# A change to a kernel

A Trainium2 kernel in raw Bass. Each change is traced through the code before it is run; then its result is given, and at the end why.

## The inputs

From the reference program:

~~~python
kernel_name = 'mk_decoder_preln_d4_seqx_r8_1fc3be'
~~~

The reference program's inputs, by name, type and shape:

~~~text
x: float32 [4, 256, 256]
ctx_1024: float32 [4, 256, 128]
fside_BxS2xS2_0: float32 [4, 256, 256]
fside_BxSx2_0: float32 [4, 256, 2]
L0_attn_norm_w: float32 [256]
L0_attn_in_proj_w: float32 [6448, 256]
L0_attn_conv_w: float32 [3072, 4]
L0_attn_conv_b: float32 [3072]
L0_attn_dt_bias: float32 [48]
L0_attn_A_log: float32 [48]
L0_attn_D_param: float32 [48]
L0_attn_inner_norm_w: float32 [3072]
L0_attn_out_proj_w: float32 [256, 3072]
L0_attn_conv_state: float32 [1, 3072, 3]
L0_attn_ssm_state: float32 [1, 48, 128, 64]
L0_xattn_Wq: float32 [128, 128]
L0_xattn_bq: float32 [128]
L0_xattn_Wk: float32 [128, 128]
L0_xattn_bk: float32 [128]
L0_ffn_gate_w: float32 [256, 64]
L0_ffn_gate_proj: float32 [64, 256, 96]
L0_ffn_up_proj: float32 [64, 256, 96]
L0_ffn_down_proj: float32 [64, 96, 256]
L1_attn_Wq: float32 [256, 256]
L1_attn_bq: float32 [256]
L1_attn_Wk: float32 [256, 256]
L1_attn_bk: float32 [256]
L1_attn_Wv: float32 [256, 256]
L1_attn_bv: float32 [256]
L1_attn_Wo: float32 [256, 256]
L1_attn_bo: float32 [256]
L1_xattn_in_proj_w: float32 [256, 128]
L1_xattn_conv_w: float32 [256, 4]
L1_xattn_conv_b: float32 [256]
L1_xattn_x_proj_w: float32 [40, 256]
L1_xattn_dt_proj_w: float32 [256, 8]
L1_xattn_dt_proj_b: float32 [256]
L1_xattn_A_log: float32 [256, 16]
L1_xattn_D: float32 [256]
L1_ffn_weight: float32 [256, 256]
L1_ffn_bias: float32 [256]
L2_attn_Wq: float32 [256, 256]
L2_attn_Wk: float32 [64, 256]
L2_attn_Wv: float32 [64, 256]
L2_attn_Wo: float32 [256, 256]
L2_ffn_w_r: float32 [256]
L2_ffn_b_r: float32 []
L2_ffn_w1: float32 [256, 1024]
L2_ffn_b1: float32 [1024]
L2_ffn_w2: float32 [1024, 256]
L2_ffn_b2: float32 [256]
L3_attn_W_in: float32 [8224, 256]
L3_attn_W_out: float32 [256, 2048]
L3_attn_gamma: float32 [2048]
L3_attn_beta: float32 [2048]
L3_attn_D: float32 [32, 64]
L3_xattn_Wq: float32 [256, 256]
L3_xattn_Wkv: float32 [128, 512]
L3_xattn_Wout: float32 [256, 256]
L3_xattn_bout: float32 [256]
L3_ffn_wg: float32 [256, 8]
L3_ffn_w1: float32 [8, 128, 256]
L3_ffn_w2: float32 [8, 256, 128]
~~~

## The kernel

This version passes the check below. Parts that the changes do not touch are left out, as marked.

~~~python
from contextlib import ExitStack
import numpy as np
import concourse.bass as bass
from concourse import mybir
F32 = mybir.dt.float32
BF16 = mybir.dt.bfloat16
ALU = mybir.AluOpType
ACT = mybir.ActivationFunctionType
AX = mybir.AxisListType.X
P = 128
B = 4
S = 256
D = 256
KT = D // P
ST = S // P
NT = B * ST
CTX = 128
LN_EPS = 1e-5
NEG = -1e30
# ... lines 20 to 38 stand in the diff
    def sbuf(self, name, shape, dtype=F32):
        return self.stack.enter_context(self.nc.sbuf_tensor(f"{self.name}_{name}", shape, dtype))
# ... lines 41 to 54 stand in the diff
        count[0] += 1
        instruction.then_inc(sem, 1)
        engine.wait_ge(sem, count[0])
        return instruction
    return link
def newton_rsqrt(nc, link, y, v, t):
    link(nc.vector.tensor_tensor(t, y, y, ALU.mult))
    link(nc.vector.tensor_tensor(t, t, v, ALU.mult))
    link(nc.vector.tensor_scalar(t, t, -0.5, 1.5, ALU.mult, ALU.add))
    link(nc.vector.tensor_tensor(y, y, t, ALU.mult))
def normalize_rms(nc, g, loads, late, residual):
    res, xn, xT = g["res"], g["xn"], g["xT"]
    H = NT // 2
    with Stage(nc, f"ln{g['stage']}") as st:
        stats = st.sbuf("stats", [P, NT, 6])
        mv = st.sbuf("mv", [P, NT, 2])
        var = st.sbuf("var", [P, 2, NT])
        logv = st.sbuf("logv", [P, 2, NT])
        y = st.sbuf("y", [P, 2, 2, NT])
        w = st.sbuf("w", [P, 2, NT])
        norm_w = st.sbuf("norm_w", [P, KT])
        pt = st.psum("pt", [P, B, KT, 512])
        (loaded, v_chain, var_ready, log_done, root, xn_ready, transposed) = st.sem(
            "loaded", "v_chain", "var_ready", "log_done", "root", "xn_ready", "transposed")
        with st.block() as block:
            @block.sync
            def _(sp):
                sp.dma_start(norm_w[:, :], g["in"]["norm_w"]).then_inc(loaded, 16)
                for to, of, sem in late[:2]:
                    sp.dma_start(to, of).then_inc(sem, 16)
                for to, of in loads:
                    sp.dma_start(to, of).then_inc(loaded, 16)
                for to, of, sem in late[2:]:
                    sp.dma_start(to, of).then_inc(sem, 16)
                sp.wait_ge(loaded, 16 * (1 + len(loads)))
            @block.vector
            def _(dve):
                link = in_order(dve, v_chain)
                for h in range(2):
                    dve.wait_ge(g["x_in"][h], 16)
                    for t in range(h * H, (h + 1) * H):
                        last = nc.vector.bn_stats(stats[:, t, :], res[:, t, :])
                link(last)
                for t in range(NT):
                    last = nc.vector.bn_aggr(mv[:, t, :], stats[:, t, :])
                link(last)
                nc.vector.tensor_scalar(var[:, 0, :], mv[:, :, 1], LN_EPS, None, ALU.add).then_inc(var_ready, 1)
                for n in range(2):
                    dve.wait_ge(root, n + 1)
                    v, r = var[:, n, :], y[:, n, 0, :]
                    link(nc.vector.tensor_tensor(w[:, 0, :], v, r, ALU.mult))
                    link(nc.vector.scalar_tensor_tensor(out=w[:, 1, :], in0=w[:, 0, :], scalar=-0.5, in1=r,
                                                        op0=ALU.mult, op1=ALU.mult))
                    link(nc.vector.scalar_tensor_tensor(out=y[:, n, 1, :], in0=w[:, 1, :], scalar=1.5, in1=r,
                                                        op0=ALU.add, op1=ALU.mult))
                    if n == 0:
                        first = y[:, 0, 1, :]
                        link(nc.vector.tensor_tensor(w[:, 0, :], mv[:, :, 1], first, ALU.mult))
                        link(nc.vector.tensor_tensor(w[:, 1, :], w[:, 0, :], first, ALU.mult))
                        nc.vector.tensor_scalar(var[:, 1, :], w[:, 1, :], LN_EPS, None, ALU.add).then_inc(var_ready, 1)
                        nc.vector.scalar_tensor_tensor(out=residual[:, 1, :], in0=mv[:, :, 0], scalar=-1.0,
                                                       in1=first, op0=ALU.mult, op1=ALU.mult)
                        nc.vector.tensor_scalar(residual[:, 0, :], first, 1.0, None, ALU.add)
                    else:
                        link(nc.vector.tensor_tensor(y[:, 1, 0, :], y[:, 0, 1, :], y[:, 1, 1, :], ALU.mult))
                for t in range(NT):
                    nc.vector.tensor_scalar(xn[:, t, :], res[:, t, :], mv[:, t, 0:1], y[:, 1, 0, t:t + 1],
                                            ALU.subtract, ALU.mult).then_inc(xn_ready, 1)
                dve.wait_ge(loaded, 16 * (1 + len(loads)))
                for b in range(0, B, 2):
                    dve.wait_ge(transposed, b + 1)
                    for k in range(KT):
                        nc.vector.tensor_scalar(xT[:, k, b, :], pt[:, b, k, 0:S], norm_w[:, k:k + 1], None, ALU.mult)
            @block.scalar
            def _(act):
                nc.scalar.preload_act_table_set(EXP_LN)
                for n in range(2):
                    act.wait_ge(var_ready, n + 1)
                    nc.scalar.activation(logv[:, n, :], var[:, n, :], ACT.Ln).then_inc(log_done, 1)
                    act.wait_ge(log_done, n + 1)
# ... lines 135 to 157 left out
def normalize(nc, g, loads=(), early=None, ones_in=(), mix=None, ahead=0, fill=(0, 0, 0)):
# ... lines 159 to 161 left out
    with Stage(nc, f"ln{g['stage']}") as st:
# ... lines 163 to 323 left out
def mamba2(nc, g):
    I = g["in"]
    with Stage(nc, "l0w") as wst:
# ... lines 327 to 330 left out
        heads = wst.sbuf("heads", [L0_H, 2])
        residual = wst.sbuf("residual", [P, 2, NT])
        w_sems = [nc.alloc_semaphore(f"l0_w{c}", num=SEM_CHUNK + c) for c in range(len(L0_CHUNKS))]
# ... lines 334 to 339 left out
        normalize_rms(nc, g, [(heads[:, :], I["l0_heads"]), (chan[:, :, :], I["l0_chan"]),
# ... lines 341 to 343 left out
        mamba2_stream(nc, g, w_in, w_out, h0, chan, heads, w_sems, last_in, residual)
def mamba2_stream(nc, g, w_in, w_out, h0, chan, heads, w_sems, last_in, residual):
    res, xT, xn, ident, maskT = g["res"], g["xT"], g["xn"], g["ident"], g["maskT"]
    I = g["in"]
# ... lines 348 to 391 left out
    with Stage(nc, "l0") as st:
# ... lines 393 to 419 left out
        py = st.psum("py", [P, 512])
# ... lines 421 to 446 left out
        with st.block() as block:
# ... lines 448 to 616 left out
            def _(act):
                nc.scalar.activation(neg_a[:, :], heads[:, 1:2], ACT.Exp).then_inc(neg_exp, 1)
                for n in range(FIRST, END):
# ... lines 620 to 666 left out
                    if has(u):
# ... lines 668 to 673 left out
                        else:
# ... lines 675 to 677 left out
                            elif b >= 1:
# ... lines 679 to 713 left out
                    if b is not None:
                        if 3 in ks:
                            if b >= 1:
                                act.wait_ge(cum_done, b)
                            nc.scalar.activation(dt[:, 0, :], pt[0:L0_H, S:2 * S], ACT.Identity,
                                                 bias=heads[:, 0:1]).then_inc(pt_read, 1)
# ... lines 720 to 940 left out
    for _ in range(n):
# ... lines 942 to 946 left out
def mixture(nc, g):
    res, xT, I = g["res"], g["xT"], g["in"]
    TOK = B * S
    with Stage(nc, "moe") as wst:
# ... lines 951 to 956 left out
        loads = [nc.alloc_semaphore(f"moe_loaded{r}", num=SEM_MOE + r) for r in range(MOE_RING)]
        normalize(nc, g, [(gate[:, :, :], I["moe_gate"])])
        with Stage(nc, "moee") as st:
# ... lines 960 to 991 left out
            with st.block() as block:
# ... lines 993 to 1018 left out
                def _(pe):
# ... lines 1020 to 1025 left out
                    for i in range(U + LAG):
# ... lines 1027 to 1037 left out
                        if i >= LAG:
                            pe.wait_ge(h_done, i - LAG + 1)
                            for e in experts(i - LAG):
                                for q in range(4):
                                    if e >= 1:
                                        pe.wait_ge(o_read, 4 * (e - 1) + q + 1)
                                    elif q == 0:
# ... lines 1045 to 1164 left out
PIECES = 4
# ... lines 1166 to 1171 left out
def load_rows(queue, stack, slot, parts, at, u, HD, done, part=slice(0, 1), of=1):
    n, f = stack.shape[2] // of, parts.shape[2] // of
    for c in range(len(PAIRS)):
        queue.dma_start(
            stack[c:6 * HD:len(PAIRS), slot, part.start * n:part.stop * n, :].rearrange("d (f h) t -> d f (h t)", f=f),
            parts[PAIRS[c][at], u, part.start * f:part.stop * f, :, :].rearrange("f (d h) t -> d f (h t)", d=HD)
        ).then_inc(done, 16)
def project_heads(nc, g, name, items, v, stacks, qparts, kparts, HD, carried, tables_of=()):
# ... lines 1180 to 1183 left out
    heads, hd = vaug.shape[2], vaug.shape[3] - 1
    with Stage(nc, name) as st:
# ... lines 1186 to 1196 left out
        cleared, tables_in = st.sem("cleared", "tables_in")
        def srcs(src, k, cols):
            return src[:, k, cols] if src.shape[1] > 1 else src[:, 0, cols]
        with st.block() as block:
            @block.tensor
            def _(pe):
                for u in steps:
# ... lines 1204 to 1216 left out
                    if u < NT:
# ... lines 1218 to 1220 left out
                        for k in range(kts):
                            last = nc.tensor.matmul(pv[:, u % 2, 0:heads * hd], srcs(vsrc, k, slice(u * P, (u + 1) * P)),
# ... lines 1223 to 1225 left out
            def _(act):
                slots = [(stack, n) for n in range(stacks[0].shape[1]) for stack in stacks]
                def clear(stack, n):
                    flat = stack[:, n, :, :].rearrange("p h t -> p (h t)").bitcast(F32)
                    nc.scalar.activation(flat, g["ones"][:, 0:1].broadcast_to([P, flat.shape[1]]), ACT.Copy,
                                         scale=0.0).then_inc(cleared, 1)
                clear(*slots[0])
                clear(*slots[1])
                for u in steps:
# ... lines 1235 to 1248 left out
                    if u < NT and vb is None:
                        act.wait_ge(v_proj, u + 1)
                        nc.scalar.copy(vaug[:, u, :, 0:hd], pv[:, u % 2, 0:heads * hd].rearrange(
# ... lines 1252 to 1255 left out
            def _(pool):
                nc.gpsimd.memset(vaug[:, :, :, hd:hd + 1], 1.0)
                pool.wait_ge(cleared, 2)
# ... lines 1259 to 1267 left out
            def _(dve):
                link = in_order(dve, v_chain)
                def add_v(t):
                    dve.wait_ge(v_proj, t + 1)
                    nc.vector.tensor_tensor(
                        vaug[:, t, :, 0:hd], pv[:, t % 2, 0:heads * hd].rearrange("p (h d) -> p h d", d=hd),
# ... lines 1274 to 1335 left out
def carry(nc, st, name, at, units):
    sems = [nc.alloc_semaphore(f"{name}_{n}", num=SEM_CARRIED + (PIECES + 1) * at + i)
            for i, n in enumerate(("sent0", "sent1", "sent2", "sent3", "first_in"))]
    return {"pieces": st.sbuf("pieces", [P, PIECES, 3, HALF], BF16), "sent": sems[:PIECES], "first_in": sems[PIECES],
# ... lines 1340 to 1343 left out
def attend(nc, g, name, H, HD, NKV, causal, scale, qparts, kparts, stacks, vaug, w_out, b_out, carried):
# ... lines 1345 to 1353 left out
    HH, W = H // 2, 2 * B
# ... lines 1355 to 1357 left out
    with Stage(nc, name) as st:
# ... lines 1359 to 1400 left out
        with st.block() as block:
# ... lines 1402 to 1445 left out
            def _(pe):
# ... lines 1447 to 1499 left out
                def turn_max(w):
                    u, heads = w // 2, slice(w % 2 * HH, (w % 2 + 1) * HH)
# ... lines 1502 to 1504 left out
                    for t in range(ST):
                        last = nc.tensor.transpose(pE[0:HH, t * P:(t + 1) * P], negm[:, u % 2, t, heads], ident[:, :])
# ... lines 1507 to 1543 left out
            def _(act):
                for i in STEPS:
# ... lines 1546 to 1564 left out
                    if w is not None:
                        u, heads = w // 2, slice(w % 2 * HH, (w % 2 + 1) * HH)
                        act.wait_ge(m_split, w + 1)
                        for n in range(3):
                            act.dma_start(qs[KR + n:KR + n + 1, u % RING, heads, :], mparts[:, w % 2, n, :]
# ... lines 1570 to 1578 left out
            def _(dve):
# ... lines 1580 to 1585 left out
                def normalized(at):
                    u, q = at // NQ, at % NQ
                    dve.wait_ge(quad_turned, at + 1)
                    heads = pX[:, 0:ST * P].rearrange("p (t h d) -> p t h d", t=ST, h=4)
                    link(nc.vector.reciprocal(rden[:, at % 2, :, :], heads[:, :, :, HD]))
                    for t in range(ST):
                        last = nc.vector.tensor_tensor(
                            o[:, u % 2, t, 4 * q * HD:4 * (q + 1) * HD].rearrange("p (h d) -> p h d", h=4),
                            heads[:, t, :, 0:HD], rden[:, at % 2, t, :, None].broadcast_to([P, 4, HD]), ALU.mult)
# ... lines 1595 to 1632 left out
def causal_attention(nc, g):
    I, xT = g["in"], g["xT"]
    H, HD = 16, 16
    src = xT[:, :, :, :].rearrange("p k b s -> p k (b s)")
    with Stage(nc, "l1") as st:
# ... lines 1638 to 1650 left out
def rotary_attention(nc, g):
    I, xT = g["in"], g["xT"]
# ... lines 1653 to 1655 left out
    with Stage(nc, "l2") as st:
# ... lines 1657 to 1671 left out
def positional_cross(nc, g):
    I, xT = g["in"], g["xT"]
# ... lines 1674 to 1676 left out
    with Stage(nc, "l3x") as st:
# ... lines 1678 to 1686 left out
        with Stage(nc, "l3xr") as rt:
# ... lines 1688 to 1720 left out
def mamba1(nc, g):
    res, xT, I = g["res"], g["xT"], g["in"]
    with Stage(nc, "m1w") as wst:
# ... lines 1724 to 1737 left out
        with Stage(nc, "m1a") as st:
# ... lines 1739 to 1881 left out
        with Stage(nc, "m1b") as st:
# ... lines 1883 to 2007 left out
def ternary(nc, g):
    res, xT, I = g["res"], g["xT"], g["in"]
    with Stage(nc, "l1fw") as wst:
        bias = wst.sbuf("bias", [P, D])
        normalize(nc, g, [(bias[:, :], I["l1f_b"])])
        with Stage(nc, "l1f") as st:
# ... lines 2014 to 2056 left out
    before = w_out[:, 0, 0:D] if j == 1 else sums[:, 0, :]
    link(nc.vector.tensor_tensor(sums[:, 0, :], before, row, ALU.add))
def half_tokens(nc, g, ahead):
    res, xT, I = g["res"], g["xT"], g["in"]
    with Stage(nc, "l2fw") as wst:
# ... lines 2062 to 2067 left out
        before = wst.sbuf("before", [P, ST, S])
        normalize(nc, g, [(w_r[:, :, :], I["l2f_wr"]), (b_r[:, :], I["l2f_br"]), (before[:, :, :], I["before"]),
                          (w1[:, :, :], I["l2f_w1"]), (b1[:, :], I["l2f_b1"])], ahead=4, fill=FILL)
        with Stage(nc, "l2f") as st:
# ... lines 2072 to 2187 left out
def top_experts(nc, g):
    res, xT, I = g["res"], g["xT"], g["in"]
    with Stage(nc, "l3fw") as wst:
# ... lines 2191 to 2196 left out
        with Stage(nc, "l3f") as st:
# ... lines 2198 to 2295 left out
def quant_experts(nc, g):
    res, xT, I, ctxT = g["res"], g["xT"], g["in"], g["ctxT"]
    ident, identb, ones = g["ident"], g["identb"], g["ones"]
    LAST = 2 * B - 1
    with Stage(nc, "l2xw") as wst:
        wgu = wst.sbuf("wgu", [P, KT, B, S])
        normalize(nc, g, [(wgu[:, :, :, :], I["l2x_gu"])], ahead=6)
        with Stage(nc, "l2x") as st:
# ... lines 2304 to 2591 left out
                        pe.wait_ge(a_done, u + 1)
                        if u >= 1:
                            pe.wait_ge(aT_done, u)
                        for t in range(ST):
                            last = nc.tensor.transpose(pt[:, t * P:(t + 1) * P], sig[:, u, t, :], ident[:, :])
                        last.then_inc(a_turned, 1)
                    turn(0)
                    turn(1)
                    weight_row(0)
                    turn_back(0)
                    turn(2)
                    product(0)
                    weight_row(1)
                    turn_back(1)
                    turn(3)
                    product(1)
                    weight_row(2)
                    turn_back(2)
                    turn_a(0)
                    product(2)
                    weight_row(3)
                    turn_back(3)
                    turn_a(1)
                    product(3)
                    turn(4)
                    turn_a(2)
                    turn(5)
                    weight_row(4)
                    turn_back(4)
                    turn_a(3)
                    product(4)
                    weight_row(5)
                    turn_back(5)
                    product(5)
                    turn(6)
                    turn(7)
                    weight_row(6)
                    turn_back(6)
                    product(6)
                    weight_row(7)
                    turn_back(7)
                    product(7)
L3_H, L3_P = 32, 64
L3_I = L3_H * L3_P
L3_J = L3_I // P
def half_tokens_then_mamba3(nc, g):
    with Stage(nc, "l3w") as wst:
        w_in = wst.sbuf("w_in", [P, KT, 4 * L3_I + L3_H])
        w_out = wst.sbuf("w_out", [P, L3_J, D + 1])
        chan = wst.sbuf("chan", [P, L3_J, 3])
        gw = wst.sbuf("gw", [P, 2, D])
        sums = wst.sbuf("sums", [P, 2, D])
        w_in_in = nc.alloc_semaphore("l3_w_in_in", num=SEM_EARLY)
        out_in = nc.alloc_semaphore("l3_out_in", num=SEM_LATE)
        cumR = wst.sbuf("cumR", [P, L3_RC, 2 * L3_CU, S])
        cumN = wst.sbuf("cumN", [P, ST, L3_H])
        half_tokens(nc, g, {"w_in": w_in, "w_out": w_out, "chan": chan, "sums": sums, "w_in_in": w_in_in,
                            "out_in": out_in})
        g["stage"] = 9
        normalize(nc, g, early=(w_in_in, 16), ahead=6, fill=FILL)
        m = {"w_in": w_in, "w_out": w_out, "chan": chan, "gw": gw, "sums": sums, "cumR": cumR, "cumN": cumN,
             "xin": wst.sbuf("xin", [P, KT, S]), "xtok": wst.sbuf("xtok", [P, ST, L3_I]),
             "yz": wst.sbuf("yz", [P, L3_J, S]),
             "squares": wst.sbuf("squares", [P, S])}
        mamba3_element(nc, g, "l3s", m, None, 0)
        with nc.Fori(0, B - 1) as b:
            mamba3_element(nc, g, "l3b", m, b, b + 1)
        mamba3_element(nc, g, "l3e", m, B - 1, None)
L3_COLS = [n * L3_I for n in range(5)]
L3_CU, L3_RC = 2, 4
def load_decay_rows(queue, m, rows, c, done):
    heads = slice(2 * L3_CU * c, 2 * L3_CU * (c + 1))
    queue.dma_start(m["cumR"][:, c % L3_RC, :, :], rows[None, heads, :].broadcast_to([P, 2 * L3_CU, S])).then_inc(done, 16)
def mamba3_element(nc, g, name, m, end, start):
    res, xT, ident, maskT = g["res"], g["xT"], g["ident"], g["maskT"]
    w_in, w_out, gw, chan, cumR, cumN = m["w_in"], m["w_out"], m["gw"], m["chan"], m["cumR"], m["cumN"]
    xin, xtok, yz, squares = m["xin"], m["xtok"], m["yz"], m["squares"]
    XC, ZC, BC, CC, AC = L3_COLS
    SC = S + P
    NC = L3_J // L3_CU
# ... lines 2672 to 2678 stand in the diff
        sz = st.sbuf("sz", [P, 2, S])
        ys = st.sbuf("ys", [P, 2, S])
        sq = st.sbuf("sq", [P, 2, S])
        dec = st.sbuf("dec", [P, 2, 2, SC])
        gg = st.sbuf("gg", [P, 2, 2, SC])
        al = st.sbuf("al", [L3_H, 2, S])
        small = st.sbuf("small", [P, 8, ST])
        tmp = st.sbuf("tmp", [P, ST, D])
        banks = st.psum("banks", [P, 8, 512])
        pbc, pz, pc, py, ptr = banks[:, 0, :], banks[:, 1, :], banks[:, 2:4, :], banks[:, 4, :], banks[:, 5, :]
        po, pa, pq = banks[:, 0:2, :], banks[:, 5, :], banks[:, 4, :]
        px = [banks[:, n, :] for n in (6, 7, 2, 3)]
        (bc_proj, bc_done, z_done, sig_done, sz_done, xtr, xd_done, cb_done, exp_done, g_done, y_done,
         ys_done, yz_done, sq_done, summed) = st.sem(
            "bc_proj", "bc_done", "z_done", "sig_done", "sz_done", "xtr", "xd_done", "cb_done",
            "exp_done", "g_done", "y_done", "ys_done", "yz_done", "sq_done", "summed")
        masked, apart = st.sem("masked", "apart")
        (x_in, a_proj, a_exp, v_chain, a_summed, stored, turned, rows, proj, taken, used, var_ready, a_chain, guess,
         gw_ready, sums_done) = st.sem(
            "x_in", "a_proj", "a_exp", "v_chain", "a_summed", "stored", "turned", "rows", "proj", "taken", "used",
            "var_ready", "a_chain", "guess", "gw_ready", "sums_done")
        rows_in = st.sem(*[f"rows_in{c}" for c in range(L3_RC)])
        def wait_rows(engine, j):
            c = j // L3_CU
            if j % L3_CU == 0 and c >= L3_RC:
                engine.wait_ge(rows_in[c % L3_RC], 16 * (c // L3_RC))
        with st.block() as block:
            @block.sync
            def _(sp):
                if heads:
                    for c in range(L3_RC, NC):
                        sp.wait_ge(masked, L3_CU * (c - L3_RC + 1))
                        sp.wait_ge(apart, L3_CU * (c - L3_RC + 1))
                        load_decay_rows(sp, m, g["l3_rows"], c, rows_in[c % L3_RC])
                    for c in range(L3_RC, NC):
                        sp.wait_ge(rows_in[c % L3_RC], 16 * (c // L3_RC))
                if start is not None:
                    sp.wait_ge(a_summed, 1)
                    sp.dma_start(g["l3_rows"], al[:, 1, :]).then_inc(stored, 16)
                    sp.wait_ge(stored, 16)
                    if heads:
                        sp.wait_ge(masked, L3_J)
                        sp.wait_ge(apart, L3_J)
                    for c in range(L3_RC):
                        load_decay_rows(sp, m, g["l3_rows"], c, rows)
                    sp.wait_ge(rows, 16 * L3_RC)
            @block.gpsimd
            def _(pool):
                if heads:
                    for j in range(L3_J):
                        if j == L3_J - 1 and start is not None:
                            pool.wait_ge(z_done, L3_J)
                            nc.gpsimd.tensor_copy(xin[:, :, :], xT[:, :, start, :]).then_inc(x_in, 1)
                        pool.wait_ge(ys_done, j + 1)
                        nc.gpsimd.tensor_tensor(yz[:, j, :], ys[:, j % 2, :], sz[:, j % 2, :],
                                                ALU.mult).then_inc(yz_done, 1)
                else:
                    nc.gpsimd.tensor_copy(xin[:, :, :], xT[:, :, start, :]).then_inc(x_in, 1)
            @block.tensor
            def _(pe):
                def pair(j):
                    if j >= 1:
                        pe.wait_ge(bc_done, j)
                    for n, c0 in enumerate((BC, CC)):
                        for k in range(KT):
                            last = nc.tensor.matmul(pbc[:, n * S:(n + 1) * S], w_in[:, k, c0 + j * P:c0 + (j + 1) * P],
                                                    xin[:, k, :], start=(k == 0), stop=(k == KT - 1))
                    last.then_inc(bc_proj, 1)
                    if j >= 1:
                        pe.wait_ge(sz_done, j)
                    for k in range(KT):
                        last = nc.tensor.matmul(pz[:, 0:S], w_in[:, k, ZC + j * P:ZC + (j + 1) * P],
                                                xin[:, k, :], start=(k == 0), stop=(k == KT - 1))
                    last.then_inc(z_done, 1)
                    if j >= 1:
                        pe.wait_ge(xd_done, j)
                    for t in range(ST):
                        last = nc.tensor.transpose(ptr[:, t * P:(t + 1) * P], xtok[:, t, j * P:(j + 1) * P], ident[:, :])
                    last.then_inc(xtr, 1)
                    pe.wait_ge(bc_done, j + 1)
# ... lines 2759 to 2793 left out
                if heads:
# ... lines 2795 to 2799 left out
                if start is not None:
                    pe.wait_ge(x_in, 1)
                    if heads:
# ... lines 2803 to 2809 left out
                if heads:
# ... lines 2811 to 2826 left out
                if not heads:
# ... lines 2828 to 2833 left out
            def _(act):
# ... lines 2835 to 2858 left out
                if heads:
# ... lines 2860 to 2877 left out
                if start is not None:
                    act.wait_ge(a_proj, 1)
                    nc.scalar.activation(al[:, 0, :], pa[0:L3_H, 0:S], ACT.Exp).then_inc(a_exp, 1)
                    if heads:
# ... lines 2882 to 2884 left out
                    for n in range(NX):
                        if n == ROOT and heads:
# ... lines 2887 to 2892 left out
            def _(dve):
# ... lines 2894 to 2915 left out
                if heads:
# ... lines 2917 to 2946 left out
                if heads:
# ... lines 2948 to 2983 left out
def lay_out(inputs):
# ... lines 2985 to 2990 left out
    def by_dim(heads, hd):
        n = min(P // hd, heads)
        at = np.arange(heads * hd).reshape(heads // n, n, hd)
        return at.swapaxes(1, 2).reshape(-1)
    i = np.arange(P)
    l1_at, l2_q, l2_k = by_dim(16, 16), by_dim(32, 8), by_dim(8, 8)
    l1_order = {"q": l1_at, "k": l1_at, "v": np.arange(D), "o": np.arange(D)}
    up = np.stack([v["L0_ffn_gate_proj"], v["L0_ffn_up_proj"]], axis=2).reshape(MOE_E // 4, 4, D, 2, MOE_F)
    shared = up[:, 3].reshape(-1, D, 2, 3, P - MOE_F).transpose(0, 3, 1, 2, 4)
    moe_up = np.concatenate([up[:, :3], shared], axis=4).reshape(MOE_N, KT, P, 2, P)
    moe_up = np.ascontiguousarray(moe_up.swapaxes(1, 2))
    down = v["L0_ffn_down_proj"].reshape(MOE_E // 4, 4, MOE_F, D)
    shared = down[:, 3].reshape(-1, 3, P - MOE_F, D)
    moe_down = np.ascontiguousarray(np.concatenate([down[:, :3], shared], axis=2).reshape(MOE_N, P, D))
    o = {
        "x": np.ascontiguousarray(v["x"]),
        "ident": np.eye(P, dtype=np.float32),
        "identb": np.eye(P, dtype=np.float32).astype(bf16),
        "maskT": np.where(i[:, None] > i[None, :], NEG, 0.0).astype(bf16),
        "mask": np.where(i[:, None] < i[None, :], NEG, 0.0).astype(bf16),
        "ones_rows": np.ones((38, HQ, S), bf16),
        "norm_w": col(v["L0_attn_norm_w"]),
        "l0_w_in": tiles(v["L0_attn_in_proj_w"].T),
        "l0_w_out": tiles(v["L0_attn_out_proj_w"].T),
        "l0_h0": np.ascontiguousarray(v["L0_attn_ssm_state"][0].swapaxes(0, 1)).reshape(L0_N, L0_I),
        "l0_chan": tiles(np.concatenate([
            v["L0_attn_conv_w"], v["L0_attn_conv_b"][:, None], np.repeat(v["L0_attn_D_param"], L0_HD)[:, None],
            v["L0_attn_inner_norm_w"][:, None], v["L0_attn_conv_state"][0]], axis=1)),
        "l0_heads": np.stack([v["L0_attn_dt_bias"], v["L0_attn_A_log"]], axis=1),
        "ctxT": np.ascontiguousarray(v["ctx_1024"].transpose(2, 0, 1)),
        "l0x_w": np.stack([v["L0_xattn_Wq"].T, v["L0_xattn_Wk"].T], axis=1),
        "l0x_b": np.stack([v["L0_xattn_bq"], v["L0_xattn_bk"]], axis=1),
        "moe_gate": tiles(v["L0_ffn_gate_w"]),
        "moe_up": moe_up,
        "moe_down": moe_down,
        "ones_rows2": np.ones((3, 32, S), bf16),
        "l1_w": tiles(np.stack([v["L1_attn_W" + n][l1_order[n]].T for n in "qkvo"], axis=1)),
        "l1_b": np.ascontiguousarray(np.stack([col(v["L1_attn_bq"][l1_at]), col(v["L1_attn_bk"][l1_at])], axis=1)),
        "l1_rows": np.ascontiguousarray(np.broadcast_to(np.stack([v["L1_attn_bv"], v["L1_attn_bo"]]), (P, 2, D))),
    }
    swap = (np.arange(D) // 8) * 8 + (np.arange(D) + 4) % 8
    wq, wk = v["L2_attn_Wq"], v["L2_attn_Wk"]
    o["l2_w"] = tiles(np.concatenate([wq[l2_q], wq[swap][l2_q], v["L2_attn_Wo"], wk[l2_k], wk[swap[:64]][l2_k],
                                      v["L2_attn_Wv"]]).T)
    inv = (1.0 / np.float32(10000.0) ** (np.arange(0, 4, dtype=np.float32) / np.float32(4))).astype(np.float32)
    ang = (np.arange(S, dtype=np.float32)[:, None] * inv[None, :]).astype(np.float32)
    d = np.stack([l2_q[i] % 8, l2_k[i % 64] % 8])
    o["l2_rope"] = np.ascontiguousarray(np.stack(
        [np.cos(ang)[:, d % 4], np.sin(ang)[:, d % 4] * np.where(d < 4, -1, 1)]).transpose(3, 2, 0, 1)
    ).astype(np.float32)
    near = np.arange(D) ^ 1
    wq, (wk, wv) = v["L3_xattn_Wq"], np.split(v["L3_xattn_Wkv"], 2, axis=1)
    o["l3x_w"] = tiles(np.stack([wq[:, l2_q], wq[:, near][:, l2_q], v["L3_xattn_Wout"]], axis=1))
    o["l3x_wk"] = np.ascontiguousarray(np.stack([wk[:, l2_q], wk[:, near][:, l2_q], wv], axis=1))[:, None]
    o["l3x_row"] = np.ascontiguousarray(np.broadcast_to(v["L3_xattn_bout"], (P, D)))
    d = l2_q[i] % 8
    o["l3x_pos"] = np.ascontiguousarray(v["fside_BxSx2_0"].reshape(B * S, 2).T[d // 4])
    freq = np.float32(10000.0) ** (-np.arange(2, dtype=np.float32) / np.float32(2))
    o["l3x_meta"] = np.stack([freq[(d // 2) % 2], np.where(d % 2, 1.0, -1.0)], axis=1).astype(np.float32)
    o["m1_w_in"] = np.ascontiguousarray(v["L1_xattn_in_proj_w"].T)
    o["m1_w_x"] = tiles(v["L1_xattn_x_proj_w"].T)
    o["m1_w_dt"] = np.ascontiguousarray(v["L1_xattn_dt_proj_w"].T)
    o["m1_chan"] = tiles(np.concatenate([v["L1_xattn_conv_w"], v["L1_xattn_conv_b"][:, None],
                                         v["L1_xattn_dt_proj_b"][:, None], v["L1_xattn_D"][:, None]], axis=1))
    o["m1_a_log"] = tiles(v["L1_xattn_A_log"])
    o["l1f_w"] = tiles(v["L1_ffn_weight"])
    o["l1f_b"] = np.ascontiguousarray(np.broadcast_to(v["L1_ffn_bias"], (P, D)))
    o["l2f_wr"] = tiles(v["L2_ffn_w_r"][:, None])
    o["l2f_br"] = np.ascontiguousarray(np.broadcast_to(v["L2_ffn_b_r"].reshape(1, 1), (P, 1)))
    o["l2f_w1"] = tiles(v["L2_ffn_w1"])
    o["l2f_b1"] = col(v["L2_ffn_b1"])
    o["l2f_w2"] = tiles(v["L2_ffn_w2"])
    o["l2f_b2"] = np.ascontiguousarray(np.broadcast_to(v["L2_ffn_b2"], (P, D)))
    token = np.arange(ST)[None, :] * P + i[:, None]
    o["before"] = (np.arange(S)[None, None, :] < token[:, :, None]).astype(np.float32)
    o["l3f_wg"] = tiles(v["L3_ffn_wg"])
    o["l3f_w1"] = tiles(v["L3_ffn_w1"].reshape(TOP_E * TOP_H, D).T)
    o["l3f_w2"] = np.ascontiguousarray(v["L3_ffn_w2"].transpose(2, 0, 1))
    e = np.arange(TOP_E)
    o["earlier"] = np.ascontiguousarray(np.broadcast_to(e[None, :] < e[:, None], (P, TOP_E, TOP_E))).astype(np.float32)
    o["l2x_gu"] = np.ascontiguousarray(v["fside_BxS2xS2_0"].transpose(2, 0, 1).reshape(KT, P, B, S).swapaxes(0, 1))
    o["l3_w_in"] = tiles(v["L3_attn_W_in"].T)
    o["l3_w_out"] = tiles(v["L3_attn_W_out"].T)
    o["l3_chan"] = tiles(np.stack([v["L3_attn_D"].reshape(-1), v["L3_attn_gamma"], v["L3_attn_beta"]], axis=1))
    return o
# ... lines 3076 to 3081 stand in the diff
        g["l0_rows"] = nc.dram_tensor("l0_rows", (2, 2, L0_H, S), F32, kind="Internal").ap()
        g["l3_rows"] = nc.dram_tensor("l3_rows", (L3_H, S), F32, kind="Internal").ap()
        g["bc_rows"] = nc.dram_tensor("bc_rows", (2 * M1_N, B * S), F32, kind="Internal").ap()
        g["score_row"] = nc.dram_tensor("score_row", (1, B * S), F32, kind="Internal").ap()
        g["rope"] = nc.dram_tensor("rope_tables", (P, 2, TOK), F32, kind="Internal").ap()
        g["parts"] = [nc.dram_tensor(f"parts_{n}", (3, D, B * S), BF16, kind="Internal").ap() for n in "qk"]
        g["res"] = res = sbuf("res", [P, NT, D])
        g["xn"] = sbuf("xn", [P, NT, D])
        g["xT"] = sbuf("xT", [P, KT, B, S])
        g["ones"] = sbuf("ones", [P, S])
        g["stats"] = sbuf("stats", [P, NT, 6])
        g["mv"] = sbuf("mv", [P, NT, 2])
        g["ident"] = sbuf("ident", [P, P])
        g["identb"] = sbuf("identb", [P, P], BF16)
        g["maskT"] = sbuf("maskT", [P, P], BF16)
        g["mask"] = sbuf("mask", [P, P], BF16)
        g["x_in"] = [nc.alloc_semaphore(f"x_in{h}", num=SEM_START + h) for h in range(2)]
        g["ident_in"] = nc.alloc_semaphore("ident_in", num=SEM_START + 2)
        with Stage(nc, "start") as st:
            with st.block() as block:
                @block.vector
                def _(dve):
                    nc.vector.memset(g["ones"][:, :], 1.0)
                @block.sync
                def _(sp):
                    for h in range(2):
                        sp.dma_start(res[:, h * NT // 2:(h + 1) * NT // 2, :],
                                     I["x"][h * B // 2:(h + 1) * B // 2].rearrange("b (t p) d -> p (b t) d", p=P)
                                     ).then_inc(g["x_in"][h], 16)
                    sp.dma_start(g["ident"][:, :], I["ident"]).then_inc(g["ident_in"], 16)
        g["ctxT"] = sbuf("ctxT", [CTX, B, S])
        with nc.sbuf_tensor("attT", [P, B, KT, S], F32) as g["attT"]:
            for n in (0, 1):
                g["stage"] = n
                STAGES[n](nc, g)
        for n in (2, 3):
            g["stage"] = n
            STAGES[n](nc, g)
        with nc.sbuf_tensor("signs", [P, KT, D], F32) as g["signs"]:
            for n in (4, 5):
                g["stage"] = n
                STAGES[n](nc, g)
        for n in range(6, 12):
            if n in STAGES:
                g["stage"] = n
                STAGES[n](nc, g)
        with Stage(nc, "end") as st:
            stored = st.sem("stored")
            with st.block() as block:
                @block.sync
                def _(sp):
                    sp.dma_start(out.rearrange("b (t p) d -> p (b t) d", p=P), res[:, :, :]).then_inc(stored, 16)
                    sp.wait_ge(stored, 16)
def kernel(**inputs):
    import concourse.bacc as bacc
    from concourse.bass_utils import run_bass_kernel_spmd
    nc = bacc.Bacc("TRN2", target_bir_lowering=False, num_devices=1)
    arrays = lay_out(inputs)
    I = {name: nc.dram_tensor(f"in_{name}", a.shape, mybir.dt.from_np(a.dtype), kind="ExternalInput").ap()
         for name, a in arrays.items()}
    out = nc.dram_tensor("out", (B, S, D), F32, kind="ExternalOutput").ap()
    build(nc, I, out)
    result = run_bass_kernel_spmd(nc, [{f"in_{n}": a for n, a in arrays.items()}], core_ids=[0])
    return result.results[0]["out"]
~~~

## The check

Each version is built for the chip and then run in the instruction-level simulator with its race detector on. The run must end, and the outputs must be finite and agree with the reference within bounds. A version can fail by a data race, a semaphore race, a deadlock, NaN or inf, wrong values, a read of memory that it has not written, or a refusal by the build. The simulator fills memory that was never written with NaN and refuses most reads of bytes that still belong to an earlier tile.

## Change 1, to the kernel above

~~~diff
--- before.py
+++ after.py
@@ -20,19 +20,42 @@
 EXP_LN = "natural_log_exp_and_others"
 SIGMOID = "sigmoid_and_others"
 EXP_TANH = "exp_and_others"
-SEM_BASE = 110
+SEM_BASE = (106, 162)
+SEM_ARRIVED = 215
 SEM_EARLY, SEM_LATE = 250, 251
 SEM_CARRIED = 200
 SEM_MOE = 240
 SEM_START = 246
 SEM_CHUNK = 252
+class Programs:
+    def __init__(self, nc):
+        self.nc = nc
+    def __enter__(self):
+        return self
+    def __exit__(self, *exc):
+        return False
+    def tensor(self, program):
+        program(self.nc.tensor)
+    def vector(self, program):
+        program(self.nc.vector)
+    def scalar(self, program):
+        program(self.nc.scalar)
+    def gpsimd(self, program):
+        program(self.nc.gpsimd)
+    def sync(self, program):
+        program(self.nc.sync)
 class Stage:
-    def __init__(self, nc, name):
-        self.nc, self.name, self.stack, self.sems = nc, name, ExitStack(), []
+    passed = 0
+    arrived = None
+    cleared = None
+    def __init__(self, nc, name, repeats=False):
+        self.nc, self.name, self.stack, self.sems, self.repeats = nc, name, ExitStack(), [], repeats
+        self.base = SEM_BASE[Stage.passed % 2]
+        self.opened = False
     def __enter__(self):
         return self
     def sem(self, *names):
-        new = [self.nc.alloc_semaphore(f"{self.name}_{n}", num=SEM_BASE + len(self.sems) + i)
+        new = [self.nc.alloc_semaphore(f"{self.name}_{n}", num=self.base + len(self.sems) + i)
                for i, n in enumerate(names)]
         self.sems += new
         return new if len(new) > 1 else new[0]
@@ -41,14 +64,31 @@
     def psum(self, name, shape, dtype=F32):
         return self.stack.enter_context(self.nc.psum_tensor(f"{self.name}_{name}", shape, dtype))
     def block(self):
-        return self.nc.Block()
+        self.opened = True
+        return Programs(self.nc)
     def __exit__(self, *exc):
         if exc[0] is None:
-            self.nc.all_engine_barrier(sems_to_clear=range(SEM_BASE, SEM_BASE + max(1, len(self.sems))))
+            if self.repeats:
+                self.nc.all_engine_barrier(sems_to_clear=range(self.base, self.base + len(self.sems)))
+            elif self.opened:
+                self.leave()
             for s in self.sems:
                 self.nc.release_semaphore(s)
             self.stack.close()
         return False
+    def leave(self):
+        nc, arrived, cleared = self.nc, Stage.arrived, Stage.cleared
+        for engine in (nc.tensor, nc.vector, nc.scalar, nc.sync):
+            if Stage.passed:
+                engine.wait_ge(cleared, Stage.passed)
+        Stage.passed += 1
+        for engine in (nc.tensor, nc.vector, nc.scalar, nc.gpsimd, nc.sync):
+            engine.drain().then_inc(arrived, 1)
+        for engine in (nc.tensor, nc.vector, nc.scalar, nc.gpsimd, nc.sync):
+            engine.wait_ge(arrived, 5 * Stage.passed)
+        if self.sems:
+            nc.gpsimd.sem_clear(range(self.base, self.base + len(self.sems)))
+        nc.gpsimd.sem_inc(cleared, 1)
 def in_order(engine, sem):
     count = [0]
     def link(instruction):
@@ -2672,7 +2712,7 @@
     NQ, TURN, FIRST_X, ROOT = L3_I // 512, 3, 4, 6
     NX = ST * NQ
     heads = end is not None
-    with Stage(nc, name) as st:
+    with Stage(nc, name, repeats=heads and start is not None) as st:
         bc = st.sbuf("bc", [P, 2, 2, S])
         xd = st.sbuf("xd", [P, 2, S])
         sig = st.sbuf("sig", [P, 2, S])
@@ -3076,6 +3116,9 @@
 def build(nc, I, out):
     ctx = ExitStack()
     g = {"in": I}
+    Stage.passed = 0
+    Stage.arrived = nc.alloc_semaphore("arrived", num=SEM_ARRIVED)
+    Stage.cleared = nc.alloc_semaphore("cleared", num=SEM_ARRIVED + 1)
     def sbuf(name, shape, dtype=F32):
         return ctx.enter_context(nc.sbuf_tensor(name, shape, dtype))
     with ctx:
~~~

### Trace

1. The hunks in order.
 - Constants: `SEM_BASE` goes from 110 to the pair `(106, 162)`, and `SEM_ARRIVED = 215` is new. The other fixed numbers stay: 200, 240, 246, 250, 251, 252.
 - `Programs`: stands in for `nc.Block()` and calls each engine's program at once on `nc.tensor`, `nc.vector`, `nc.scalar`, `nc.gpsimd` or `nc.sync`.
 - `Stage`: class counters, `self.base` chosen by the parity of `Stage.passed`, and flags `repeats` and `opened`.
 - `__exit__` and `leave`: a hand-made barrier on semaphores `arrived` and `cleared`. The old barrier remains only for `repeats`.
 - `mamba3_element`: `repeats=heads and start is not None`.
 - `build`: resets `passed` and allocates 215 and 216.

2. Numbers. Base 0 spans 106 to 161 (56) and base 1 spans 162 to 199 (38) before `SEM_CARRIED = 200`.
 - `carry` takes `SEM_CARRIED + (PIECES + 1) * at + i` with `PIECES = 4`, so each `at` takes five. With `at` of 0, 1, 2 it fills 200 to 214, just below 215. The calls to `carry` are left out.
 - 215 and 216 stand below `SEM_MOE = 240`.
 - The one large stage whose list of names is shown in full is `mamba3_element`: 15 + 2 + 16 + 4 = 37 names. On base 1 that reaches 198.
 - `normalize_rms` has 7.
 - The list for stage `l0` is left out. Its parity follows from the code: `start` leaves with `passed` = 1, `ln0` takes 162 and leaves with 2, and `l0` takes 106, the wider range. Nothing printed collides.

3. Does a nested stage share its parent's range while both hold semaphores? `l0w`, `moe`, `l3w` and `l2xw` enclose inner stages. `l3w` is constructed at the same parity as some inner stage, but its semaphores come from `nc.alloc_semaphore(..., num=SEM_EARLY)` and `SEM_LATE`, not `st.sem`. In the old code every stage began at 110, so a parent with its own `sem` names would have claimed the numbers of its child. No printed parent has any.

4. First trip of `leave`, stage `start`. `if Stage.passed:` is false, so no wait on `cleared`. `passed` becomes 1. Five `drain().then_inc(arrived, 1)` bring `arrived` to 5, and all five engines wait for 5. `self.sems` is empty, so nothing is cleared, and `cleared` becomes 1.
 Second trip, `ln0`: four engines wait `cleared` >= 1, `arrived` goes to 10, and Pool clears 162 to 168 and raises `cleared` to 2.
 Third trip, `l0`: the four wait `cleared` >= 2, so the clear of base 1 is past before any arrives at 15. Only after 15 can the next stage use base 1 again.

5. Can an early engine's next arrival meet a late engine's present wait? An engine's increment number k+1 stands after its own `wait_ge(arrived, 5 * k)` in program order, and that wait needs all five earlier increments. A slow engine may then read 5k+1, but `wait_ge` of 5k was already satisfied by the proper five. The counter is never cleared, so no wait can be missed. This pairing is sound.

6. Is the clear ordered against the waits in the stage it ends? Each engine's last stage wait precedes its drain in its stream, and the Trainium skill's PSUM page says a standalone barrier should put the increment on a drain, since drain waits until the engine is fully idle. Pool's `sem_clear` follows `wait_ge(arrived, 5 * Stage.passed)`. Hence every wait and every engine increment of that stage is done. The increments of the sync engine's DMAs are not covered by a drain; `normalize_rms` closes its own with `sp.wait_ge(loaded, 16 * (1 + len(loads)))`, the `end` stage with `sp.wait_ge(stored, 16)`, and `mamba3_element` with waits on `stored`, `rows` and `rows_in`. The unfinished `x_in` DMAs of `start` use numbers 246 and up, outside any cleared range.

7. Can `sem_inc(cleared, 1)` overtake `sem_clear` on Pool? Both are semaphore operations, which the Trainium skill classes as executed on the sequencer, in program order there. Whether the range clear is a longer handler it does not say. Pool has been drained before both. No printed line shows an overtaking.
 Pool omits the wait on `cleared`, but it is the engine that performs the clears, so its order is its own stream.

8. Memory between stages. Removing `Block` takes away whatever ordering its exit gave, and the parent's exit no longer emits a barrier. The inner stage that opened a block still passes five drains and five waits before its `stack.close()`, and the parent closes after that with no printed instruction between. So the next tenant of an SBUF or PSUM address starts after all engines went idle. DMAs keep the waits they had.

9. The loop. Let `l3s` be built at `passed` = p: `heads` is false, so `repeats` is false; it uses base p%2 and leaves with p+1. Inside `nc.Fori`, `l3b` has `end=b` and `start=b+1`, so `repeats` is true; it takes the other base. That base was cleared after `ln9`, and each of the four engines waited for that clear in the `l3s` exit.
 Each of the three trips ends with `all_engine_barrier(sems_to_clear=...)` over its 37 numbers, so a trip starts from zero. `Stage.passed` is not moved by `l3b`, which is right for code traced once and run three times. `l3e` then takes the same base as `l3b`, already cleared by the barrier. Its `leave` waits `cleared` >= p+1, which the `l3s` exit provides. No monotone count sits inside the loop.

10. `Programs` methods return None, so the decorated `_` becomes None, and no later line uses it. The programs run in source order; the printed closures such as `wait_rows`, `in_order` and `srcs` are defined before the engine programs that use them. `preload_act_table_set` stays on the scalar engine inside its program.

11. Forecast: no fault follows from the printed lines. The riskiest new access is the reuse of a semaphore range two stages after its clear; `engine.wait_ge(cleared, Stage.passed)` ahead of the drains closes it. Remaining doubt lies in left-out semaphore lists that might exceed 38 on base 1, and in numbers 106 to 109 being free. A pass is expected.

Verdict before the run: it passes the check (chance of passing: 77 in 100).

### Result

The version passed the check.

## Why change 1 passed

A near version failed with a semaphore race:

~~~text
SemaphoreRace: PE (I-21617) increments semaphore 162:l3b_bc_proj from 0 to 1 but is not ordered after Pool (I-22678), which cleared it: on hardware the increment may land before that and be discarded.
~~~

From that version to this one:

~~~diff
--- before.py
+++ after.py
@@ -48,6 +48,7 @@
     passed = 0
     arrived = None
-    def __init__(self, nc, name):
-        self.nc, self.name, self.stack, self.sems = nc, name, ExitStack(), []
+    cleared = None
+    def __init__(self, nc, name, repeats=False):
+        self.nc, self.name, self.stack, self.sems, self.repeats = nc, name, ExitStack(), [], repeats
         self.base = SEM_BASE[Stage.passed % 2]
         self.opened = False
@@ -68,5 +69,7 @@
     def __exit__(self, *exc):
         if exc[0] is None:
-            if self.opened:
+            if self.repeats:
+                self.nc.all_engine_barrier(sems_to_clear=range(self.base, self.base + len(self.sems)))
+            elif self.opened:
                 self.leave()
             for s in self.sems:
@@ -75,13 +78,16 @@
         return False
     def leave(self):
-        nc, arrived = self.nc, Stage.arrived
+        nc, arrived, cleared = self.nc, Stage.arrived, Stage.cleared
+        for engine in (nc.tensor, nc.vector, nc.scalar, nc.sync):
+            if Stage.passed:
+                engine.wait_ge(cleared, Stage.passed)
         Stage.passed += 1
         for engine in (nc.tensor, nc.vector, nc.scalar, nc.gpsimd, nc.sync):
-            engine.drain()
-            engine.sem_inc(arrived, 1)
+            engine.drain().then_inc(arrived, 1)
         for engine in (nc.tensor, nc.vector, nc.scalar, nc.gpsimd, nc.sync):
             engine.wait_ge(arrived, 5 * Stage.passed)
         if self.sems:
             nc.gpsimd.sem_clear(range(self.base, self.base + len(self.sems)))
+        nc.gpsimd.sem_inc(cleared, 1)
 def in_order(engine, sem):
     count = [0]
@@ -2707,5 +2713,5 @@
     NX = ST * NQ
     heads = end is not None
-    with Stage(nc, name) as st:
+    with Stage(nc, name, repeats=heads and start is not None) as st:
         bc = st.sbuf("bc", [P, 2, 2, S])
         xd = st.sbuf("xd", [P, 2, S])
@@ -3113,4 +3119,5 @@
     Stage.passed = 0
     Stage.arrived = nc.alloc_semaphore("arrived", num=SEM_ARRIVED)
+    Stage.cleared = nc.alloc_semaphore("cleared", num=SEM_ARRIVED + 1)
     def sbuf(name, shape, dtype=F32):
         return ctx.enter_context(nc.sbuf_tensor(name, shape, dtype))
~~~

The easiest place to break is `l3b`, the only stage printed inside `nc.Fori(0, B - 1)`. Its code is traced once and run three times, so `SEM_BASE[Stage.passed % 2]` cannot alternate between trips: every trip uses one range. A threshold such as `5 * Stage.passed` is fixed too, and since `arrived` only grows, a later trip finds it already met.

The near version sent `l3b` through `leave`. After the arrival wait, PE could start the next trip while Pool's `sem_clear` of the same range was still due. The message fits: PE increments `162:l3b_bc_proj` with no order after Pool's clear. The clear's id, I-22678, is above PE's I-21617, so likely it is the clear at the end of the loop body, met across the back edge.

This version passes `repeats=heads and start is not None`, true only for `l3b`, and `__exit__` then runs `all_engine_barrier(sems_to_clear=...)`. `Stage.passed` stays still, and `l3e` starts on a range that the barrier has cleared. The rule comes from the message: an increment must be ordered after the clear of its semaphore.

The older kernel used that full barrier at every stage exit. A wait on `cleared` alone inside the loop would likely not suffice, its threshold being fixed as well (not run).

The trace in hindsight. The forecast was right. Step 9 decided it: three trips, one base, a full barrier per trip, and no growing count in the loop. Recounted: 15 + 2 + 16 + 4 = 37 names, 162 to 198; bases of 56 and 38 numbers; `carry` up to 214 for `at` of 0, 1 and 2. Step 11 named the two-stage reuse as riskiest; the near run shows the loop was the tighter place, which step 9 had already closed. Step 2 rested on left-out semaphore lists and `carry` calls, and step 7 left the order of `sem_clear` and `sem_inc` open. The pass settles for this build and simulator that the ranges fit and that no race is seen there; it settles neither for the chip.

To carry over. When a full barrier is replaced by alternating semaphore ranges and growing counts chosen while tracing, check each stage inside a runtime loop: range and thresholds stay fixed over the trips, so the clear must be ordered before the next trip's first increment by something that works anew each time.
